# A change to a kernel

A Trainium2 kernel in Tile for eight cores. Each change is traced through the code before it is run; then its result is given, and at the end why.

## The inputs

From the reference program:

~~~python
kernel_name = 'mk_xattn_seq_d1_seqx_r4_473709'
_drawn_inputs = setup_float32
def setup_float32(seed: int=0):
    np.random.seed(seed)
    _w = jnp.asarray
    def _rec_inputs():
        import jax
        import jax.numpy as jnp
        _rk = jax.random.key(0)
        x = -0.000125 + 0.9999 * jax.random.normal(jax.random.fold_in(_rk, 1), (2, 512, 512), jnp.float32)
        _lenS = 512 - jax.random.randint(jax.random.fold_in(_rk, 7), (2,), 0, max(1, 512 // 4) + 1, jnp.int32)
        _lenS2 = 1024 - jax.random.randint(jax.random.fold_in(_rk, 8), (2,), 0, max(1, 1024 // 4) + 1, jnp.int32)
        _ctx_1024P = jax.random.normal(jax.random.fold_in(_rk, 11), (2, 16, 256), jnp.float32)
        _ctx_1024c = jax.random.dirichlet(jax.random.fold_in(_rk, 511), 0.3 * jnp.ones((16,), jnp.float32), (2, 1024))
        _ctx_1024t = jnp.einsum('bsk,bkd->bsd', _ctx_1024c, _ctx_1024P)
        _ctx_1024t = _ctx_1024t * jax.lax.rsqrt(jnp.mean(jnp.square(_ctx_1024t)) + 1e-12) * 0.953939
        ctx_1024 = 4.13588e-05 + 0.999923 * (_ctx_1024t + 0.3 * jax.random.normal(jax.random.fold_in(_rk, 611), (2, 1024, 256), jnp.float32))
        return (x, ctx_1024)
    x, ctx_1024 = _rec_inputs()
    def _L0_xattn_setup():
        import jax, jax.numpy as jnp
        import numpy as np
        EPS = 1e-06
        def _rmsnorm(x, w):
            var = jnp.mean(jnp.square(x), axis=-1, keepdims=True)
            return x * jax.lax.rsqrt(var + EPS) * w
        key = jax.random.key(0)
        ks = jax.random.split(key, 6)
        B, N, M = (4, 1024, 512)
        d_model, memory_dim = (512, 256)
        hidden_states = jax.random.normal(ks[0], (B, N, d_model), dtype=jnp.float32)
        memory = jax.random.normal(ks[1], (B, M, memory_dim), dtype=jnp.float32)
        W_mem = jax.random.normal(ks[2], (d_model, memory_dim), dtype=jnp.float32) / np.sqrt(memory_dim)
        W_gate = jax.random.normal(ks[3], (d_model, 2 * d_model), dtype=jnp.float32) / np.sqrt(2 * d_model)
        b_gate = jax.random.normal(ks[4], (d_model,), dtype=jnp.float32) * 0.01
        norm_w = jnp.ones((d_model,), dtype=jnp.float32)
        return {'hidden_states': hidden_states, 'memory': memory, 'W_mem': W_mem, 'W_gate': W_gate, 'b_gate': b_gate, 'norm_w': norm_w}
    _L0_xattn_all = _L0_xattn_setup()
    _L0_xattn_in = {k: v for k, v in _L0_xattn_all.items() if k in ('W_mem', 'W_gate', 'b_gate', 'norm_w')}
    del _L0_xattn_all
    return {'x': x, 'ctx_1024': ctx_1024, 'L0_xattn_W_mem': _L0_xattn_in['W_mem'], 'L0_xattn_W_gate': _L0_xattn_in['W_gate'], 'L0_xattn_b_gate': _L0_xattn_in['b_gate'], 'L0_xattn_norm_w': _L0_xattn_in['norm_w']}
def setup_float32(seed=0):
    import zlib
    import numpy as np
    out = dict(_drawn_inputs(seed))
    spreads = {'L0_xattn_norm_w': (1.0, 0.2)}
    factors = {'L0_xattn_b_gate': 53.777}
    for name, (base, spread) in spreads.items():
        noise = np.random.default_rng([zlib.crc32(name.encode()), seed]).standard_normal(out[name].shape)
        drawn = base * np.exp(spread * noise) if base else spread * noise
        out[name] = jnp.asarray(drawn.astype(out[name].dtype))
    for name, factor in factors.items():
        out[name] = (out[name] * factor).astype(out[name].dtype)
    return out
def setup_inputs():
    return {k: jnp.asarray(v).astype(jnp.bfloat16) for k, v in setup_float32(0).items()}
~~~

## The kernel

This version passes the check below.

~~~python
import math
import concourse.bass as bass
import concourse.tile as tile
from concourse import mybir
from concourse.kernels.custom_comms.operand import DstId, remote_transfer
from concourse.libnrt import (
    PhysicalAddress,
    get_dma_mask_from_physical,
    logical_to_physical_core_id,
)
BF = mybir.dt.bfloat16
F32 = mybir.dt.float32
ACTF = mybir.ActivationFunctionType
ALU = mybir.AluOpType
AX = mybir.AxisListType.X
ET = mybir.EngineType
P = 128
D = 512
E = 256
M = 1024
EPS = 1e-6
LANES = (7, 8)
FAN = 5
SCALE = 1.0 / (D ** 0.5)
def input_shard_spec():
    return {
        "x": ("core_a", ("core_b", "hbm"), None),
        "ctx_1024": ("core_a", None, None),
        "L0_xattn_W_gate": (("core_b", "hbm"), None),
    }
def phys_of(arm, rank):
    base = arm.logical - arm.logical % 8 - 128 * (arm.logical // 128)
    return logical_to_physical_core_id(base + rank, arm.node_id_4, trn_type="TRN2")
def engines_of(mask):
    return [e for e in range(16) if mask >> e & 1]
def bits(engines):
    return sum(1 << e for e in engines)
def share(tc, cc, sem, src, dst):
    nc = tc.nc
    for arm in tc.SwitchCoreId([ET.Pool]):
        rank = arm.logical % 8
        me = arm.pa.phys
        masks = [get_dma_mask_from_physical(me, phys_of(arm, r)) for r in range(8)]
        taken, transfers = 0, []
        for r in range(rank - rank % 4, rank - rank % 4 + 4):
            if r == rank:
                continue
            use = bits(engines_of(masks[r] & ~taken)[:FAN])
            taken |= use
            pa = PhysicalAddress.from_phys(phys_of(arm, r))
            transfers.append(
                remote_transfer(
                    dst_ids=[DstId(rid=pa.rid, pnc=pa.pnc)], dma_engine_mask=use,
                    remote_sem=sem.sem, src=src, dst=dst[:, rank % 4],
                )
            )
        cc.remote_dma_fused(transfers)
        nc.gpsimd.tensor_copy(dst[:, rank % 4], src)
def kernel(tc, ins, outs):
    nc = tc.nc
    x_d = ins["x"][0]
    ctx_d = ins["ctx_1024"][0]
    wm_d = ins["L0_xattn_W_mem"]
    wg_d = ins["L0_xattn_W_gate"]
    b_d = ins["L0_xattn_b_gate"]
    nw_d = ins["L0_xattn_norm_w"]
    out_d = outs[0]
    with (
        tc.tile_pool(name="sb", bufs=1) as sb,
        tc.tile_pool(name="ps", bufs=1, space=bass.MemoryType.PSUM) as ps,
    ):
        x = sb.tile([P, D], BF, name="x")
        ctx = sb.tile([P, 8, E], BF, name="ctx")
        wm = sb.tile([P, 4, E], BF, name="wm")
        wg = sb.tile([P, 2 * D], BF, name="wg")
        bias = sb.tile([P, D], BF, name="bias")
        nw = sb.tile([P, D], BF, name="nw")
        ident = sb.tile([P, P], BF, name="ident")
        ones = sb.tile([P, P], BF, name="ones")
        junk = sb.tile([P, D], BF, name="junk")
        xT = sb.tile([P, 4, P], BF, name="xT")
        xwT = sb.tile([P, 2, P], BF, name="xwT")
        ctxT = sb.tile([P, 2, M], BF, name="ctxT")
        wms = sb.tile([P, E], BF, name="wms")
        slabw = sb.tile([P, 2, P], BF, name="slabw")
        wallw = sb.tile([P, 4, 2, P], BF, name="wallw")
        slabx = sb.tile([P, 4, P], BF, name="slabx")
        slabm = sb.tile([P, 2, P], BF, name="slabm")
        g2s = sb.tile([P, 4, P], BF, name="g2s")
        wallx = sb.tile([P, 4, 4, P], BF, name="wallx")
        wallm = sb.tile([P, 4, 2, P], BF, name="wallm")
        allf = sb.tile([P, 8, D], BF, name="allf")
        allr = sb.tile([P, 8], F32, name="allr")
        mx = sb.tile([P, 2], F32, name="mx")
        negm = sb.tile([P, 1], F32, name="negm")
        dm = sb.tile([P, 1], F32, name="dm")
        euler = sb.tile([P, 1], F32, name="euler")
        fa = sb.tile([P, 1], F32, name="fa")
        ex = sb.tile([P, M], BF, name="ex")
        expT = sb.tile([P, 8, P], BF, name="expT")
        s2 = sb.tile([P, 3], F32, name="s2")
        s1 = sb.tile([P, 2], F32, name="s1")
        rs = sb.tile([P, 1], BF, name="rs")
        dfa = sb.tile([P, P], BF, name="dfa")
        cas = sb.tile([P, E], BF, name="cas")
        rbs = sb.tile([P, P], F32, name="rbs")
        cT = sb.tile([P, 2, P], BF, name="cT")
        th = sb.tile([P, D], BF, name="th")
        t1 = sb.tile([P, D], BF, name="t1s")
        f = sb.tile([P, D], BF, name="f")
        seen = sb.tile([P, 1], BF, name="seen")
        fw = sb.tile([P, D], BF, name="fw")
        sq = sb.tile([P, D], BF, name="sq")
        ss = sb.tile([P, 1], F32, name="ss")
        v = sb.tile([P, 2], F32, name="v")
        rstd = sb.tile([P, 1], F32, name="rstd")
        o = sb.tile([P, E], BF, name="o")
        on = sb.tile([P, 8, D], BF, name="on")
        collective = tc.collective(
            replica_groups=[list(range(8))], shared_outs=[wallx[:], wallm[:], wallw[:], allf[:], allr[:]],
            sems=7,
        )
        with collective as cc, tc.manual_schedule():
            sem_x, sem_m = cc.sems[0:2]
            sem_w = cc.sems[6]
            sem_f = (cc.sems[2:4], cc.sems[4:6])
            nc.sync.dma_start(out=x[:], in_=x_d[:, :])
            nc.sync.dma_start(out=wg[:, 0:D], in_=wg_d[:, 0:D])
            ctx_r = ctx_d[:, :].rearrange("(p c) e -> p c e", c=8)
            wm_r = wm_d[:, :].rearrange("(c p) e -> p c e", p=P)
            pairs = [slice(2 * q, 2 * q + 2) for q in range(4)]
            nc.sync.dma_start(out=ctx[:, pairs[0], :], in_=ctx_r[:, pairs[0], :])
            nc.sync.dma_start(out=ctx[:, pairs[1], :], in_=ctx_r[:, pairs[1], :])
            nc.sync.dma_start(out=wm[:, pairs[0], :], in_=wm_r[:, pairs[0], :])
            nc.sync.dma_start(out=wm[:, pairs[1], :], in_=wm_r[:, pairs[1], :])
            nc.sync.dma_start(out=ctx[:, pairs[2], :], in_=ctx_r[:, pairs[2], :])
            nc.sync.dma_start(out=ctx[:, pairs[3], :], in_=ctx_r[:, pairs[3], :])
            nc.sync.dma_start(out=wg[:, D : 2 * D], in_=wg_d[:, D : 2 * D])
            for arm in tc.SwitchCoreId([ET.SP]):
                k = arm.logical % 4
                nc.sync.dma_start(out=wms[:], in_=wm_d[k * P : (k + 1) * P, :])
            nc.sync.dma_start(out=nw[:], in_=nw_d[:].unsqueeze(0).to_broadcast([P, D]))
            nc.vector.memset(ones[:], 1.0)
            nc.vector.memset(junk[:], 0.0)
            nc.vector.memset(euler[:], math.e)
            nc.gpsimd.affine_select(
                out=ident[:], in_=ones[:], compare_op=ALU.is_equal, fill=0.0, base=0,
                pattern=[[-1, P]], channel_multiplier=1,
            )
            nc.gpsimd.memset(bias[:], 0.0)
            nc.gpsimd.dma_start(out=bias[0:1, :], in_=b_d[:].unsqueeze(0))
            nc.scalar.preload_act_table(ACTF.Exp)
            warm = ps.tile([P, D], F32, name="warm", tag="g", bufs=1)
            for i in range(13):
                nc.tensor.matmul(
                    warm[:, 0:P], junk[:, 0:P], junk[:, 0:P], start=True, stop=True
                )
            t = ps.tile([P, 4, P], BF, name="t0", tag="tr", bufs=2)
            for c in range(4):
                nc.tensor.transpose(t[:, c, :], x[:, c * P : (c + 1) * P], ident[:])
            nc.vector.tensor_copy(xT[:], t[:])
            def slab_turn(half, dst, tag):
                tw = ps.tile([P, 4, P], BF, name="tw", tag=tag, bufs=2 if tag == "tr" else 1)
                for c in range(4):
                    nc.tensor.transpose(
                        tw[:, c, :], wg[:, (4 * half + c) * P : (4 * half + c + 1) * P], ident[:]
                    )
                nc.scalar.copy(dst, tw[:])
            slab_turn(0, slabx[:], "sl")
            share(tc, cc, sem_x, slabx[:], wallx[:])
            def turn(q):
                tag = ("tr", "tr", "sl", "tr")[q]
                t = ps.tile([P, 2, 2, P], BF, name="t1", tag=tag, bufs=2 if tag == "tr" else 1)
                for eb in range(2):
                    for c in range(2):
                        nc.tensor.transpose(
                            t[:, eb, c, :], ctx[:, q * 2 + c, eb * P : (eb + 1) * P], ident[:]
                        )
                copy = nc.scalar.copy if q == 2 else nc.vector.tensor_copy
                copy(ctxT[:, :, q * E : (q + 1) * E], t[:].rearrange("p b c n -> p b (c n)"))
            turn(0)
            turn(1)
            xw = [
                ps.tile([P, P], F32, name="xw0", tag="misc", bufs=1),
                ps.tile([P, P], F32, name="xw1", tag="mc", bufs=1),
            ]
            for d2 in range(2):
                for eb in range(2):
                    for dc in (2 * d2, 2 * d2 + 1):
                        nc.tensor.matmul(
                            xw[eb][:], wm[:, dc, eb * P : (eb + 1) * P], xT[:, dc, :],
                            start=dc == 0, stop=dc == 3,
                        )
            nc.vector.tensor_scalar_mul(xwT[:, 0, :], xw[0][:], SCALE)
            nc.scalar.mul(xwT[:, 1, :], xw[1][:], SCALE)
            turn(2)
            turn(3)
            sc = [
                ps.tile([P, 512], F32, name="sc0", tag="sc0", bufs=1),
                ps.tile([P, 512], F32, name="sc1", tag="sc1", bufs=1),
            ]
            def scores(h, lo, hi):
                for eb in range(2):
                    nc.tensor.matmul(
                        sc[h][:, lo:hi], xwT[:, eb, :], ctxT[:, eb, h * 512 + lo : h * 512 + hi],
                        start=eb == 0, stop=eb == 1,
                    )
            scores(0, 0, 512)
            nc.vector.tensor_reduce(mx[:, 0:1], sc[0][:], axis=AX, op=ALU.max, negate=True)
            slab_turn(1, g2s[:], "tr")
            scores(1, 0, 256)
            scores(1, 256, 512)
            nc.vector.tensor_reduce(mx[:, 1:2], sc[1][:], axis=AX, op=ALU.max, negate=True)
            nc.vector.tensor_tensor(negm[:], mx[:, 0:1], mx[:, 1:2], op=ALU.min)
            nc.scalar.activation(
                ex[:, 0:512], sc[0][:], ACTF.Exp, bias=mx[:, 0:1], accum_out=s2[:, 0:1]
            )
            nc.gpsimd.tensor_tensor(dm[:], negm[:], mx[:, 0:1], op=ALU.subtract)
            nc.gpsimd.tensor_tensor(fa[:], euler[:], dm[:], op=ALU.pow)
            for k in range(2):
                nc.scalar.activation(
                    ex[:, 512 + k * E : 512 + (k + 1) * E], sc[1][:, k * E : (k + 1) * E],
                    ACTF.Exp, bias=negm[:], accum_out=s2[:, 1 + k : 2 + k],
                )
            g = [
                ps.tile([P, E], F32, name="g0", tag="g", bufs=1),
                ps.tile([P, E], F32, name="g1", tag="misc", bufs=1),
            ]
            for h in range(2):
                nc.tensor.matmul(
                    g[h][:], ones[:], bias[:, h * E : (h + 1) * E], start=True, stop=False
                )
            tm = ps.tile([P, 2, P], BF, name="tm", tag="sl", bufs=1)
            for eb in range(2):
                nc.tensor.transpose(tm[:, eb, :], wms[:, eb * P : (eb + 1) * P], ident[:])
            nc.scalar.mul(slabw[:], tm[:], 0.5)
            mp = ps.tile([P, 2, P], F32, name="mp", tag="mc", bufs=1)
            for eb in range(2):
                for dc in range(4):
                    nc.tensor.matmul(
                        mp[:, eb, :], wm[:, dc, eb * P : (eb + 1) * P], g2s[:, dc, :],
                        start=dc == 0, stop=dc == 3,
                    )
            nc.vector.tensor_copy(slabm[:], mp[:])
            share(tc, cc, sem_m, slabm[:], wallm[:])
            nc.gpsimd.tensor_scalar_mul(dfa[:], ident[:], fa[:])
            share(tc, cc, sem_w, slabw[:], wallw[:])
            cc.wait_inc(sem_x, 3 * FAN, acquire=[wallx[:]])
            def gate_x(h, chunks):
                for k in chunks:
                    nc.tensor.matmul(
                        g[h][:], xT[:, k, :], wallx[:, 2 * h : 2 * h + 2, k, :],
                        start=False, stop=False,
                    )
            gate_x(0, (0, 1))
            def turn_ex(k, tag, copy):
                t = ps.tile([P, 2, P], BF, name="t4", tag=tag, bufs=2 if tag == "tr" else 1)
                for c in range(2):
                    lo = (2 * k + c) * P
                    nc.tensor.transpose(t[:, c, :], ex[:, lo : lo + P], ident[:])
                copy(expT[:, pairs[k], :], t[:])
            turn_ex(0, "tr", nc.vector.tensor_copy)
            turn_ex(1, "tr", nc.vector.tensor_copy)
            gate_x(0, (2, 3))
            gate_x(1, (0, 1))
            ca = ps.tile([P, E], F32, name="ca", tag="sc0", bufs=1)
            def context_a(chunks):
                for c in chunks:
                    nc.tensor.matmul(
                        ca[:], expT[:, c, :], ctx[:, c, :], start=c == 0, stop=c == 3
                    )
            turn_ex(2, "mc", nc.vector.tensor_copy)
            nc.vector.scalar_tensor_tensor(
                s1[:, 0:1], s2[:, 0:1], fa[:], s2[:, 1:2], op0=ALU.mult, op1=ALU.add
            )
            nc.vector.tensor_add(s1[:, 1:2], s1[:, 0:1], s2[:, 2:3])
            context_a((0, 1, 2))
            turn_ex(3, "tr", nc.vector.tensor_copy)
            with nc.allow_low_precision("broadcast through the PE array in bf16"):
                nc.vector.reciprocal(rs[:], s1[:, 1:2])
            context_a((3,))
            for eb in range(2):
                es = slice(eb * P, (eb + 1) * P)
                nc.scalar.copy(cas[:, es], ca[:, es])
            cs = [
                ps.tile([P, P], F32, name="cs0", tag="sc1", bufs=1),
                ps.tile([P, P], F32, name="cs1", tag="tr", bufs=2),
            ]
            def context(eb, chunks):
                for c in chunks:
                    nc.tensor.matmul(
                        cs[eb][:], ctx[:, c, eb * P : (eb + 1) * P], expT[:, c, :],
                        start=c == 4, stop=False,
                    )
            def add_a(eb):
                nc.tensor.matmul(
                    cs[eb][:], cas[:, eb * P : (eb + 1) * P], dfa[:], start=False, stop=True
                )
            context(0, (4,))
            rb = ps.tile([P, P], F32, name="rb", tag="mc", bufs=1)
            nc.tensor.matmul(
                rb[:], rs[:].to_broadcast([P, P]), ident[:], start=True, stop=True
            )
            context(1, (4,))
            nc.vector.tensor_copy(rbs[:], rb[:])
            context(0, (5,))
            context(1, (5,))
            context(0, (6, 7))
            add_a(0)
            nc.vector.tensor_mul(cT[:, 0, :], cs[0][:], rbs[:])
            context(1, (6, 7))
            add_a(1)
            nc.vector.tensor_mul(cT[:, 1, :], cs[1][:], rbs[:])
            gate_x(1, (2, 3))
            cc.wait_inc(sem_m, 3 * FAN, acquire=[wallm[:]])
            mc = [
                ps.tile([P, E], F32, name="mc0", tag="sc0", bufs=1),
                ps.tile([P, E], F32, name="mc1", tag="mc", bufs=1),
            ]
            halves = [slice(0, E), slice(E, D)]
            for h in range(2):
                for eb in range(2):
                    nc.tensor.matmul(
                        g[h][:], cT[:, eb, :], wallm[:, 2 * h : 2 * h + 2, eb, :],
                        start=False, stop=eb == 1,
                    )
                nc.scalar.activation(th[:, halves[h]], g[h][:], ACTF.Tanh, scale=0.5)
            cc.wait_inc(sem_w, 3 * FAN, acquire=[wallw[:]])
            nc.vector.tensor_copy(seen[:], th[:, 0:1])
            for h in range(2):
                for eb in range(2):
                    nc.tensor.matmul(
                        mc[h][:], cT[:, eb, :], wallw[:, 2 * h : 2 * h + 2, eb, :], start=eb == 0, stop=eb == 1
                    )
                nc.vector.scalar_tensor_tensor(
                    t1[:, halves[h]], th[:, halves[h]], 1.0, mc[h][:], op0=ALU.add, op1=ALU.mult
                )
            first, second = halves
            for hs in halves:
                nc.vector.tensor_add(f[:, hs], t1[:, hs], x[:, hs])
            nc.vector.tensor_mul(fw[:, first], f[:, first], nw[:, first])
            nc.scalar.preload_act_table_set("natural_log_exp_and_others")
            nc.scalar.activation(
                sq[:, first], f[:, first], ACTF.Square, scale=D ** -0.5, accum_out=ss[:]
            )
            nc.vector.tensor_tensor_reduce(
                out=sq[:, second], in0=f[:, second], in1=f[:, second],
                scale=1.0 / D, scalar=EPS, op0=ALU.mult, op1=ALU.add, accum_out=v[:, 0:1],
            )
            nc.vector.tensor_mul(fw[:, second], f[:, second], nw[:, second])
            nc.scalar.activation(v[:, 1:2], ss[:], ACTF.Ln, bias=v[:, 0:1])
            nc.scalar.activation(rstd[:], v[:, 1:2], ACTF.Exp, scale=-0.5)
            out_r = out_d[:, :, :].rearrange("b (r p) d -> p (b r) d", p=P)
            for arm in tc.SwitchCoreId([ET.Pool, ET.SP, ET.DVE, ET.Activation]):
                rank = arm.logical % 8
                pd = phys_of(arm, 0)
                pa = PhysicalAddress.from_phys(pd)
                every = engines_of(get_dma_mask_from_physical(arm.pa.phys, pd))
                far = rank // 4
                if rank:
                    def send(dst, src, sem, engines):
                        cc.remote_dma(
                            dst, src, remote_sem=sem, pid=pa.pnc, routing_id=pa.rid,
                            dma_engine_mask=bits(engines),
                        )
                    send(allf[:, rank, first], fw[:, first], sem_f[far][0], every[: LANES[far]])
                    send(allr[:, rank : rank + 1], rstd[:], sem_f[far][0], every[7:8])
                    nc.vector.tensor_scalar_mul(o[:], fw[:, second], rstd[:])
                    send(allf[:, rank, second], o[:], sem_f[far][1], every[:8])
                else:
                    nc.vector.tensor_scalar_mul(on[:, 0, :], fw[:], rstd[:])
                    nc.sync.dma_start(out=out_r[:, 0, :], in_=on[:, 0, :])
                    for far in range(2):
                        slots = slice(4, 8) if far else slice(1, 4)
                        cc.wait_inc(
                            sem_f[far][0], (3 + far) * (LANES[far] + 1),
                            acquire=[allf[:, slots, first], allr[:, slots]],
                        )
                        for r in range(slots.start, slots.stop):
                            mul = nc.scalar.mul if r in (3, 7) else nc.vector.tensor_scalar_mul
                            mul(on[:, r, first], allf[:, r, first], allr[:, r : r + 1])
                        nc.sync.dma_start(out=out_r[:, slots, first], in_=on[:, slots, first])
                    for far in range(2):
                        slots = slice(4, 8) if far else slice(1, 4)
                        cc.wait_inc(
                            sem_f[far][1], (3 + far) * 8, acquire=[allf[:, slots, second]]
                        )
                        nc.sync.dma_start(out=out_r[:, slots, second], in_=allf[:, slots, second])
~~~

## The check

Each version is built for the chip and then run in the instruction-level simulator with its race detector on. The run must end, and the outputs must be finite and agree with the reference within bounds. A version can fail by a data race, a semaphore race, a deadlock, NaN or inf, wrong values, a read of memory that it has not written, or a refusal by the build. The simulator fills memory that was never written with NaN and refuses most reads of bytes that still belong to an earlier tile. Tile gives a tile its slot at its first write; tiles of one tag take their slots in the order in which the code first writes them, while other ready work may be reordered; a deadlock over slots is found when the kernel is built. The race detector takes semaphore waits and drains, with what follows from them, as order. Queue order serves between TensorE's matmuls and transposes, except in the row-tile case below; on another engine it does not order a compute instruction's write after an earlier compute instruction's read, whatever the distance. It also counts as data races, when nothing orders them, two engines on one PSUM bank and 32-partition quadrant, reads included; two matmuls from different row tiles of one tiling mode into one bank and quadrant; and two Pool instructions in which different Q7 cores both read or both write the same 16 partitions, the cores being counted from each operand's start partition. A wait on an engine's compute instruction covers its earlier compute instructions. Most reads of SBUF or PSUM bytes last written under another tensor's name are refused, padding included.

## Change 1, to the kernel above

~~~diff
--- before.py
+++ after.py
@@ -20,7 +20,7 @@
 M = 1024
 EPS = 1e-6
 LANES = (7, 8)
-FAN = 5
+FAN = 4
 SCALE = 1.0 / (D ** 0.5)
 def input_shard_spec():
     return {
@@ -230,10 +230,6 @@
                 nc.tensor.matmul(
                     g[h][:], ones[:], bias[:, h * E : (h + 1) * E], start=True, stop=False
                 )
-            tm = ps.tile([P, 2, P], BF, name="tm", tag="sl", bufs=1)
-            for eb in range(2):
-                nc.tensor.transpose(tm[:, eb, :], wms[:, eb * P : (eb + 1) * P], ident[:])
-            nc.scalar.mul(slabw[:], tm[:], 0.5)
             mp = ps.tile([P, 2, P], F32, name="mp", tag="mc", bufs=1)
             for eb in range(2):
                 for dc in range(4):
@@ -261,6 +257,10 @@
                 copy(expT[:, pairs[k], :], t[:])
             turn_ex(0, "tr", nc.vector.tensor_copy)
             turn_ex(1, "tr", nc.vector.tensor_copy)
+            tm = ps.tile([P, 2, P], BF, name="tm", tag="sl", bufs=1)
+            for eb in range(2):
+                nc.tensor.transpose(tm[:, eb, :], wms[:, eb * P : (eb + 1) * P], ident[:])
+            nc.scalar.mul(slabw[:], tm[:], 0.5)
             gate_x(0, (2, 3))
             gate_x(1, (0, 1))
             ca = ps.tile([P, E], F32, name="ca", tag="sc0", bufs=1)
~~~

### Trace

1. The diff, hunk by hunk.
 - `FAN = 5` becomes `FAN = 4`. It touches `use` in `share` and the three waits `3 * FAN` on `sem_x`, `sem_m` and `sem_w`.
 - The `tm` block is removed from between the bias matmuls and `mp`. It holds a PSUM tile of tag "sl", two transposes of `wms`, and `nc.scalar.mul(slabw[:], tm[:], 0.5)`.
 - The same block is added after `turn_ex(1, ...)` and before `gate_x(0, (2, 3))`, with the same tag, shapes and indices.

2. FAN: does each receiver still get the count it waits for? `use = bits(engines_of(masks[r] & ~taken)[:FAN])` takes at most four engines for each of three peers. The passing version waited for 15, so each sender then supplied five engines toward each receiver. With four taken per peer, `taken` never holds more than eight engines before the third peer, against ten before. For the first peer the selection is a prefix of the old one. For later peers `taken` is a different set, so the available engines could differ. If every mask holds all 16 engines, the picks are 0-3, 4-7 and 8-11. If the masks are narrower, their contents come from `get_dma_mask_from_physical`, which is not printed. In either case a smaller first pick removes a subset of what it removed before. The second pick is the first four left in its mask, all of them among the old first five or engines newly freed. The third mask would have to lose to newly picked lower engines to fall under four, and since at most eight are taken and five were left after ten, no shortfall is visible.

3. Counts: three senders give 3 * 4 = 12 increments by the convention under which 3 * 5 = 15 passed. The waits read 12 for all three semaphores. Each semaphore is used by one `share` only, so no other increments can meet its wait. `sem_f` does not use FAN: `LANES[far] + 1` and `8` stay. This place closes.

4. PSUM tag "sl", one slot: the first writes in code order are `tw` (half 0), the `turn(2)` tile, then `tm`. The `turn(2)` tile is read by `nc.scalar.copy` well before. Between the old and new positions of `tm`, only tags "mc" and "tr" are taken, by `mp` and by the tiles of `turn_ex(0)` and `turn_ex(1)`. No "sl" tile lies there or later. The order of owners is unchanged, so no slot cycle arises from it. The last line that closes this is `tag="sl", bufs=1` on `tm`, which no later tile repeats.

5. Operands of the moved block: `wms` is loaded by the SP DMA inside the `SwitchCoreId` arm, `ident` by `affine_select`, both far earlier. The transposes write BF to a BF PSUM tile as before. ScalarE reads PSUM and writes SBUF, which is legal. The neighbours on TensorE are transposes of `ex` and `gate_x`; `tm` has its own bank, apart from `g`.

6. Who writes `slabw`, and when, against its reader? The only writer is `nc.scalar.mul(slabw[:], tm[:], 0.5)`. The readers are in `share(tc, cc, sem_w, slabw[:], wallw[:])`: three `remote_transfer(... src=src ...)` in `cc.remote_dma_fused(transfers)`, then `nc.gpsimd.tensor_copy(dst[:, rank % 4], src)`. The code order after the change is:
 - `mp`, then `slabm`, `share(sem_m)`, `dfa`
 - `share(sem_w)`, reading `slabw`
 - `cc.wait_inc(sem_x, 3 * FAN, ...)`, `gate_x(0, (0, 1))`, `turn_ex(0)`, `turn_ex(1)`
 - `tm` and the write of `slabw`.
 In the version before, the write stood above `mp`, so it preceded the share.

7. Can something else order the write before the read? Dependencies are drawn from each tile's access history as instructions are traced, so a read with no write before it has no producer to wait on. The later write becomes a write after a read: it waits for the share, not the reverse. `tc.manual_schedule()` has no line that would hoist the block. No memset or DMA touches `slabw` either; `sb.tile([P, 2, P], BF, name="slabw")` only names it. A slot is even given only at the first write, which comes after these reads.

8. Consequence by hand on rank 0: `use` covers peers 1, 2, 3, and all three transfers take their source from 256 bf16 per partition, 512 bytes, that nobody has written under that name. The Pool copy into `wallw[:, 0]` reads the same bytes. If the read were let through, memory fill would carry NaN into `wallw`, `mc`, `t1` and the outputs. The refusal of the read comes first, at build or at the Pool share.

9. Deadlock as an alternative: the write of `slabw` waits for Pool's reads, and those wait for nothing that depends on the write. `cc.wait_inc(sem_w, ...)` can be met by 12 increments carrying garbage. No cycle is visible.

10. Weighing: FAN, the tag order and the operands hold. The moved write leaves `share(... slabw ...)` reading an unwritten tile on every core and every schedule. NaN would be only its later effect. The forecast is a read of memory never written.

Verdict before the run: it reads memory that it has not written, or goes out of bounds (chance of passing: 3 in 100).

### Result

The version read memory that it had not written, or went out of bounds.

~~~text
concourse.bass_interp.WorkerFailure: Worker process crashed during simulation: 2 (exit code 1), 3 (exit code 1), 8 (exit code 1)
Worker 2 raised RuntimeError: Attempt to read data for sbuf tensor slabw_113 (id: 19) accessed memory that's uninitialized
(The other workers' errors are in this exception's `raised`, and on stderr.)
~~~

## Trying a fix

Steps 6 to 8 found it: `slabw_113` (id 19) is `slabw`, which worker 2 read in `share(tc, cc, sem_w, ...)` before `nc.scalar.mul` wrote it. The repair must trace the write first; moving the share below the moved block keeps `FAN = 4` and that move.

~~~diff
--- before.py
+++ after.py
@@ -241,5 +241,4 @@
             share(tc, cc, sem_m, slabm[:], wallm[:])
             nc.gpsimd.tensor_scalar_mul(dfa[:], ident[:], fa[:])
-            share(tc, cc, sem_w, slabw[:], wallw[:])
             cc.wait_inc(sem_x, 3 * FAN, acquire=[wallx[:]])
             def gate_x(h, chunks):
@@ -262,4 +261,5 @@
                 nc.tensor.transpose(tm[:, eb, :], wms[:, eb * P : (eb + 1) * P], ident[:])
             nc.scalar.mul(slabw[:], tm[:], 0.5)
+            share(tc, cc, sem_w, slabw[:], wallw[:])
             gate_x(0, (2, 3))
             gate_x(1, (0, 1))
~~~

The three transfers and the Pool copy now follow the only write of `slabw`, so they wait for it. The share also follows the `sem_x` declaration, which does not block sends, and precedes the `sem_w` wait. No tile changes its slot order. The remaining risk is `FAN = 4`, never reached by the failed run: three senders should give 12, provided every mask leaves four engines. That seems a small risk. Chance of passing: 88 in 100.

The patched version passed the check.

The patch cures the fault and gives up no part of the change. The pass confirms the new order with `FAN = 4` and waits of 12 in the simulator; the patched version was not run on a chip. The forecast calls `FAN = 4` "never reached by the failed run", but the shares of `slabx` and `slabm`, which use it too, stand before the read that failed.

## Why change 1 failed

The rule that unwritten memory may as a rule not be read is the check's; the missing dependency follows from the code order. Before the change, the multiply standing above `mp` protected the share. A chip would be harmed as well (not run): `slabw` would be sent holding whatever SBUF contained, and `wallw` feeds the `mc` matmuls and the output.

The trace in hindsight. Steps 6 and 7 decided it. Step 2 holds, although the body of `get_dma_mask_from_physical` is left out: the passing run's waits of 15, with at most five engines per peer, imply five for each, and the eight engines taken now all lie among the ten taken before, so the third peer still has at least five to pick four from. Step 8 says that refusal may come "at build or at the Pool share"; the message shows it during simulation. The doubt over FAN is settled for the simulator by the patched version, which keeps 4 engines per peer and waits of 12.

To carry over. When a producing block is moved down, check that every reader of its output, remote transfers and local copies alike, still stands after it in the code, since a read that the code places before a write does not wait for that write.
